# A change to a kernel

A Trainium2 kernel in Tile. Each change is traced through the code before it is run; then its result is given, and at the end why.

## The inputs

The reference program's inputs, by name, type and shape:

~~~text
x: float32 [2, 512, 1024]
ctx_4096: float32 [2, 1024, 1024]
g_xattn: float32 [1]
g_ffn: float32 [1]
L0_xattn_x1_scale: float32 [1]
L0_xattn_x1_zp: float32 [1]
L0_xattn_x2_scale: float32 [1]
L0_xattn_x2_zp: float32 [1]
L0_ffn_router_w: float32 [1024, 16]
L0_ffn_router_b: float32 [16]
L0_ffn_router_bias: float32 [16]
L0_ffn_ew1: float32 [16, 1024, 256]
L0_ffn_eb1: float32 [16, 256]
L0_ffn_ew2: float32 [16, 1024, 256]
L0_ffn_eb2: float32 [16, 256]
L0_ffn_ew3: float32 [16, 256, 1024]
L0_ffn_eb3: float32 [16, 1024]
L0_ffn_sw1: float32 [1024, 512]
L0_ffn_sb1: float32 [512]
L0_ffn_sw2: float32 [1024, 512]
L0_ffn_sb2: float32 [512]
L0_ffn_sw3: float32 [512, 1024]
L0_ffn_sb3: float32 [1024]
~~~

## The kernel

This version passes the check below. Parts that the changes do not touch are left out, as marked.

~~~python
from contextlib import ExitStack
import concourse.bass as bass
import concourse.tile as tile
from concourse import mybir
from concourse.bass import ds, ts
from concourse.masks import make_identity
from concourse._compat import with_exitstack
F32 = mybir.dt.float32
F32R = mybir.dt.float32r
BF16 = mybir.dt.bfloat16
U8 = mybir.dt.uint8
I32 = mybir.dt.int32
AF = mybir.ActivationFunctionType
ALU = mybir.AluOpType
AX = mybir.AxisListType
P = 128
D = 1024
KD = D // P
B = 2
S = 512
TB = S // P
NT = B * TB
E = 16
QC = 32
NQ = P // QC
G = 4
INTER = 256
EC = INTER // P
SC = 2 * INTER // P
NC = SC + 2 * EC
KH = KD // 2
EPS = 1e-5
PAD = 128
NSLAB = 17
NW2K = 7
LOWEST = -3.4028234663852886e38
LOADS = "x.1 x.3 c.0 c.1 x.2 c.2 c.3 c.4 c.5 c.6 c.7.0 c.7.1 w.1.1 x.4 b w.1.0 w.0.1 x.5 w.0.0"
START = """
# ... lines 39 to 75 left out
):
# ... lines 77 to 79 left out
    wide = ctx.enter_context(tc.tile_pool(name="wide", bufs=1))
    octs = ctx.enter_context(tc.tile_pool(name="octs", bufs=14))
    slabs = ctx.enter_context(tc.tile_pool(name="slabs", bufs=NSLAB))
    const = ctx.enter_context(tc.tile_pool(name="const", bufs=1))
    small = ctx.enter_context(tc.tile_pool(name="small", bufs=3))
    route = ctx.enter_context(tc.tile_pool(name="route", bufs=1))
    ps_mm = ctx.enter_context(tc.tile_pool(name="ps_mm", bufs=6, space=bass.MemoryType.PSUM))
    ps_tr = ctx.enter_context(tc.tile_pool(name="ps_tr", bufs=2, space=bass.MemoryType.PSUM))
    spill = ctx.enter_context(tc.tile_pool(name="spill", bufs=1, space=bass.MemoryType.DRAM))
    def slab(name, dtype, shape=(P, D)):
        return slabs.tile(list(shape), dtype, tag="slab", name=name)
    def octo(name, dtype, shape):
        return octs.tile(list(shape), dtype, tag="oct", name=name)
    zero = wide.tile([P, S], BF16, name="zero")
    ones = wide.tile([P, P], F32, name="ones")
    ident_b = wide.tile([P, P], BF16, name="ident_b")
    wide.tile([P, PAD], U8, name="pad")
    def bank(name, dtype=F32, shape=(P, 512)):
        return ps_mm.tile(list(shape), dtype, tag="mm", name=name)
    def tbank(name, dtype=F32, shape=(P, 512)):
        return ps_tr.tile(list(shape), dtype, tag="tr", name=name)
    sc_in = const.tile([P, 6], F32, name="sc_in")
    nc.sync.dma_start(sc_in, scal.partition_broadcast(P))
    X = [None] * NT
    x_after = [spill.tile([P, D], F32, name=f"x_after{t}") for t in range(NT)]
    h_dram = [spill.tile([P, KH, B * S], F32, name=f"h{n}") for n in ("shared", "routed")]
    h_all = [h_dram[c // SC][:, c % SC] for c in range(NC)]
    dq = [nc.sync]
    def load_x(t, parts=1):
        X[t] = slab(f"X{t}", F32)
        for h in range(parts):
            cols = ts(h, D // parts)
            dq[0].dma_start(X[t][:, cols], xf[ts(t, P), cols])
    mhalf = const.tile([P, 1], F32, name="mhalf")
    nc.vector.memset(mhalf, -0.5)
    warm = const.tile([P, 1], F32, name="warm")
    nc.scalar.activation(warm, mhalf, AF.Silu)
    ident = const.tile([P, P], F32, name="ident")
    make_identity(nc, ident)
    nc.scalar.copy(ident_b, ident)
    rs = const.tile([P, 4], F32, name="rs")
    nc.vector.reciprocal(rs, sc_in[:, 0:4])
    rs1, rs2 = rs[:, 0:1], rs[:, 2:3]
    nz = const.tile([P, 4], F32, name="nz")
    nc.vector.tensor_scalar(nz, sc_in[:, 0:4], -1.0, None, ALU.mult)
    z8 = const.tile([P, 4], U8, name="z8")
    nc.vector.tensor_copy(z8, sc_in[:, 0:4])
    zodd = const.tile([P, 4], F32, name="zodd")
    nc.vector.tensor_tensor(zodd, z8, sc_in[:, 0:4], ALU.is_equal)
    z1c, z2c, nz1, nz2 = sc_in[:, 1:2], sc_in[:, 3:4], nz[:, 1:2], nz[:, 3:4]
    def pick(eng):
        return {"act": nc.scalar, "dve": nc.vector, "pool": nc.gpsimd}[eng]
    def copy(eng, out, src):
        if eng == "act":
            nc.scalar.copy(out, src)
        else:
            pick(eng).tensor_copy(out, src)
    def centre(eng, out, q8, nz):
        if eng == "act":
            nc.scalar.activation(out, q8, AF.Identity, bias=nz)
        else:
            pick(eng).tensor_scalar(out, q8, nz, 1.0, ALU.add, ALU.mult)
    H = D // 2
    half = lambda h: ts(h, H)
# ... lines 144 to 147 left out
    def bn(t, h):
        if h == 0:
            st_[t] = small.tile([P, 2, 6], F32, name=f"st{t}", tag="st", bufs=4)
        nc.vector.bn_stats(st_[t][:, h, :], X[t][:, half(h)])
    def ag(t):
        mv_[t] = small.tile([P, 2], F32, name=f"mv{t}", tag="mv", bufs=4)
        nc.vector.bn_aggr(mv_[t], st_[t])
    def qa(t, eng):
        rb = [small.tile([P, 1], F32, name=f"{n}{t}", tag=n, bufs=4) for n in ("r", "qa", "qb")]
        ab_[t] = rb
        pick(eng).tensor_scalar(rb[0], mv_[t][:, 1:2], EPS, None, ALU.add)
    def qp(t):
        r = ab_[t][0]
        nc.gpsimd.tensor_tensor(r, r, mhalf, ALU.pow)
    def qr(t, eng):
        r, a, b = ab_[t]
        pick(eng).tensor_mul(a, r, rs1)
        pick(eng).tensor_scalar(b, mv_[t][:, 0:1], a, z1c, ALU.mult, ALU.subtract)
    def qn(t, eng):
        b = ab_[t][2]
        pick(eng).tensor_scalar(b, b, -1.0, None, ALU.mult)
    def q8(t, eng, h=None):
        if h in (0, None):
            q8_[t] = small.tile([P, D], U8, name=f"q8x{t}", tag="w2k", bufs=NW2K)
        a, b = ab_[t][1:]
        out, src = q8_[t][:, cols(h)], X[t][:, cols(h)]
        if eng == "act":
            nc.scalar.activation(out, src, AF.Identity, bias=b, scale=a)
        else:
            pick(eng).tensor_scalar(out, src, a, b, ALU.mult, ALU.subtract)
    def qc(t, eng, h=None):
        if h in (0, None):
            qx_[t] = small.tile([P, D], BF16, name=f"qx{t}", tag="w2k", bufs=NW2K)
        centre(eng, qx_[t][:, cols(h)], q8_[t][:, cols(h)], nz1)
    def qt(t, h=None):
        if h in (0, None):
            pq_[t] = tbank(f"pq{t}", BF16, (P, KD, P))
        for k in range(KD)[tiles(h)]:
            nc.tensor.transpose(pq_[t][:, k, :], qx_[t][:, ts(k, P)], ident_b)
    def qe(t, eng, h=None):
        copy(eng, qT[t // TB][:, t % TB, tiles(h)], pq_[t][:, tiles(h)])
    c8_, raws, qT, cq, acc = {}, {}, {}, {}, {}
    def c8(b, k, eng, h=None):
        if h in (0, None):
            c8_[b, k] = small.tile([P, D], U8, name=f"q8c{b}_{k}", tag="w2k", bufs=NW2K)
        out, src = c8_[b, k][:, cols(h)], raws[b, k][:, cols(h)]
        if eng == "act":
            nc.scalar.activation(out, src, AF.Identity, bias=z2c, scale=rs2)
        else:
            pick(eng).tensor_scalar(out, src, rs2, z2c, ALU.mult, ALU.add)
    def cc(b, k, eng, h=None):
        centre(eng, cq[b][k // KH][:, k % KH, cols(h)], c8_[b, k][:, cols(h)], nz2)
    def mm(t, k, h=None):
        b = t // TB
        if k == 0:
            acc[t] = [bank(f"at{t}_{h}") for h in range(2)]
        for h in range(2) if h is None else (h,):
            nc.tensor.matmul(
                acc[t][h], qT[b][:, t % TB, k, :], cq[b][k // KH][:, k % KH, half(h)], start=(k == 0), stop=(k == KD - 1)
            )
    sq_, md_, xn_, px_ = {}, {}, {}, {}
    def e(t, h):
        if h == 0:
            sq_[t] = [small.tile([P, 2], F32, name=f"{n}{t}", tag=n, bufs=4) for n in "sq"]
        xs = X[t][:, half(h)]
        nc.vector.scalar_tensor_tensor(
            xs, acc[t][h], cx_scale, xs, ALU.mult, ALU.add, accum_out=sq_[t][0][:, h : h + 1]
        )
    def sq(t, h):
        if h == 0:
            xn_[t] = slab(f"xn{t}", F32)
        s, q = sq_[t]
        nc.scalar.activation(
            xn_[t][:, half(h)], X[t][:, half(h)], AF.Square,
            bias=s[:, h : h + 1], scale=-float(H), accum_out=q[:, h : h + 1],
        )
    def fm(t, eng):
        s, eng = sq_[t][0], pick(eng)
        d = small.tile([P, 1], F32, name=f"d{t}", tag="d", bufs=4)
        eng.tensor_tensor(d, s[:, 0:1], s[:, 1:2], ALU.subtract)
        eng.tensor_scalar(d, d, d, H / 2.0, ALU.mult, ALU.mult)
        nm = small.tile([P, 1], F32, name=f"nm{t}", tag="nm", bufs=4)
        eng.tensor_scalar(nm, s[:, 0:1], s[:, 1:2], -1.0 / D, ALU.add, ALU.mult)
        md_[t] = nm, d
    def fc(t, eng):
        d = md_[t][1]
        pick(eng).tensor_scalar(d, sq_[t][1][:, 0:1], d, EPS * D * H * H, ALU.add, ALU.add)
    def fa(t, eng):
        d = md_[t][1]
        pick(eng).tensor_scalar(d, sq_[t][1][:, 1:2], d, 1.0 / (D * H * H), ALU.add, ALU.mult)
    def fr(t):
        d = md_[t][1]
        nc.gpsimd.tensor_tensor(d, d, mhalf, ALU.pow)
    def fn(t, h):
        nm, r = md_[t]
        nc.vector.tensor_scalar(xn_[t][:, half(h)], X[t][:, half(h)], nm, r, ALU.add, ALU.mult)
    def px(t, q, where="t"):
        px_[t, q] = (bank if where == "m" else tbank)(f"px{t}_{q}", F32, (P, 4, P))
        for k in range(4):
            nc.tensor.transpose(px_[t, q][:, k, :], xn_[t][:, ts(4 * q + k, P)], ident)
    def part(t):
        return slice(None), slice(None), ts(t % TB, P)
    def xh(t, q, eng):
        copy(eng, XH[t // TB][q][part(t)], px_[t, q])
    def xl(t, q):
        b, p = t // TB, part(t)
        nc.vector.tensor_tensor(XL[b][q][p], px_[t, q], XH[b][q][p].bitcast(F32), ALU.subtract)
    def xc(t, q):
        if not xs[1]:
            xs[1].extend(slab(f"xf1_{i}", F32, (P, 2, S)) for i in range(4))
        for i in range(2):
            nc.scalar.mul(xs[1][2 * q + i][:, :, ts(t % TB, P)], px_[t, q][:, ts(i, 2)], -1.0)
    def xd(t):
        nc.sync.dma_start(x_after[t], X[t])
    def ud(c, lo):
        nc.sync.dma_start(h_all[c][:, lo : lo + 256], sa_[c, lo])
    def split(raw, hi, lo):
        nc.scalar.copy(hi, raw)
        nc.vector.tensor_tensor(lo, raw, hi.bitcast(F32), ALU.subtract)
        return hi, lo
    def split_in_two(name, raw):
        return split(raw, *(slab(f"{name}{n}", F32R, tuple(raw.shape)) for n in "hl"))
    def split_in_one(name, raw):
        both = octo(name, F32R, (P, 2, *raw.shape[1:]))
        return split(raw, both[:, 0], both[:, 1])
    def load_up(name, w1, w2, c):
        raws = []
        for n, w in (("a", w1), ("b", w2)):
            raw = slab(f"{name}{n}{c}r", F32, (P, KD, P))
            dq[0].dma_start(raw, w(c))
            raws.append(raw)
        return raws
    def up_mm(name, c, b, w, lo=0, n=S, i=(0, 1)):
        cols = slice(lo, lo + n)
        got = []
        for i in i:
            p = bank(f"{name}p{c}_{b}_{lo}_{i}")[:, :n]
            wh, wl = w[i]
            for wx, xx, first, last in ((wh, XH, True, False), (wh, XL, False, False), (wl, XH, False, True)):
                for k in range(KD):
                    nc.tensor.matmul(
                        p, wx[:, k, :], xx[b][k // KH][:, k % KH, cols],
                        start=first and k == 0, stop=last and k == KD - 1,
                    )
            got.append(p)
        return got
    def temp(name, n=S):
        return small.tile([P, S], F32, name=name, tag="w2k", bufs=NW2K)[:, :n]
    def up_post(name, acc, b1, b2, n=S):
        sa = temp(name, n)
        nc.scalar.activation(sa, acc[0], AF.Silu, bias=b1)
        nc.vector.scalar_tensor_tensor(sa, acc[1], b2, sa, ALU.add, ALU.mult)
        return sa
    def prep_pair(name, wa, wb, W):
        lo, hi = slice(0, KH), slice(KH, KD)
        h, l = split_in_two(f"{name}a", wa)
        W["B11"], W["B21"] = (h[:, lo], l[:, lo]), (h[:, hi], l[:, hi])
        nc.vector.tensor_tensor(wa[:, lo], wa[:, lo], wb[:, lo], ALU.subtract)
        yield
        nc.vector.tensor_tensor(wb[:, lo], wb[:, hi], wb[:, lo], ALU.subtract)
        yield
        b22 = slab(f"{name}b22", F32R, (P, KD, P))
        W["B22"] = split(wb[:, hi], b22[:, lo], b22[:, hi])
        nc.vector.scalar_tensor_tensor(wb[:, hi], wa[:, lo], -1.0, wb[:, hi], ALU.mult, ALU.subtract)
        nc.vector.tensor_tensor(wa[:, hi], wa[:, hi], wb[:, hi], ALU.add)
        yield
        for n, t in (("32", wb), ("14", wa)):
            h, l = split_in_two(f"{name}t{n}", t)
            W[f"T{n[0]}"], W[f"T{n[1]}"] = (h[:, lo], l[:, lo]), (h[:, hi], l[:, hi])
            yield
    def pair(name, W, b1, b2, ci, gates=None, between=(), keep=()):
        pa, pb, pc = (bank(f"{name}{n}") for n in "ABC")
        between = iter(between)
        def product(p, a, w, first):
            (xh, xl), (wh, wl) = A[a], W[w]
            for x, w, f, l in ((xh, wh, first, False), (xl, wh, False, False), (xh, wl, False, True)):
                for k in range(KH):
                    nc.tensor.matmul(
                        p, w[:, k, :], x[:, k, :], start=f and k == 0, stop=l and k == KH - 1,
                        skip_group_check=not first,
                    )
        def meanwhile():
            for step in next(between, ()):
                step()
        def gated(silu, b):
            if gates is not None:
                nc.gpsimd.tensor_tensor(silu, silu, gates[:, ts(b, S)], ALU.mult)
        def done(h, silu, b):
            got = keep[0] if keep and b == 0 else h
            nc.vector.tensor_tensor(got, h, silu, ALU.mult)
            nc.sync.dma_start(h_all[ci][:, ts(b, S)], got)
        s1, s6, s7, s11 = (temp(f"{name}{n}") for n in ("s1", "s6", "s7", "s11"))
        product(pa, "A11", "B11", True)
        meanwhile()
        nc.scalar.copy(s1, pa)
        product(pb, "S2", "T2", True)
        meanwhile()
        nc.vector.scalar_tensor_tensor(s6, pb, b2, s1, ALU.add, ALU.add)
        product(pa, "A12", "B21", False)
        meanwhile()
        nc.scalar.activation(s11, pa, AF.Silu, bias=b1)
        gated(s11, 0)
        product(pb, "S3", "T3", False)
        meanwhile()
        nc.vector.scalar_tensor_tensor(s7, pb, b2, s1, ALU.add, ALU.add)
        product(pc, "S1", "T1", True)
        meanwhile()
        nc.vector.tensor_tensor(s7, pc, s7, ALU.add)
        product(pb, "A22", "T4", False)
        meanwhile()
        nc.vector.tensor_tensor(s1, pb, s1, ALU.add)
        nc.scalar.activation(s1, s1, AF.Silu, bias=b1)
        gated(s1, 1)
        done(s7, s1, 1)
        product(pc, "S4", "B22", False)
        meanwhile()
        nc.vector.tensor_tensor(s6, pc, s6, ALU.add)
        done(s6, s11, 0)
    def new_x(name):
        return [octo(f"{name}{q}", F32R, (P, KH, S)) for q in range(2)]
    XH, XL = [None] * B, [None] * B
    sw1c = lambda c: sw1[:, ts(c, P)].rearrange("(k p) n -> p k n", p=P)
    sw2c = lambda c: sw2[:, ts(c, P)].rearrange("(k p) n -> p k n", p=P)
    def load_w(c, i):
        wr.setdefault(c, {})[i] = slab(f"s{'ab'[i]}{c}r", F32, (P, KD, P))
        nc.sync.dma_start(wr[c][i], (sw1c, sw2c)[i](c))
    def load_c(b, k, h=None):
        if h in (0, None):
            if b == 0 or k < 6:
                if k % 2 == 0:
                    raws[b] = octo(f"cr{b}_{k}", F32, (P, 2, D))
                raws[b, k] = raws[b][:, k % 2]
            else:
                raws[b, k] = slab(f"cr{b}_{k}", F32)
        nc.sync.dma_start(raws[b, k][:, cols(h)], cx[b, ts(k, P), cols(h)])
    wsh = {}
    wr = {}
    NB = 2 * SC + 2 * E * EC
    br = const.tile([NB, P], F32, name="br")
    load_x(0, 2)
    for load in LOADS.split():
# ... lines 389 to 394 left out
        elif kind == "w":
            load_w(*at)
        else:
            nc.sync.dma_start(br, hbias)
    tg = const.tile([P, 2], F32, name="tg")
    nc.scalar.activation(tg, sc_in[:, 4:6], AF.Tanh)
    cx_scale = const.tile([P, 1], F32, name="cx_scale")
    nc.vector.tensor_mul(cx_scale, sc_in[:, 0:1], sc_in[:, 2:3])
    nc.vector.tensor_mul(cx_scale, cx_scale, tg[:, 0:1])
    tgf = tg[:, 1:2]
    bT = const.tile([P, NB], F32, name="bT")
    sb1c = lambda c: bT[:, c : c + 1]
    sb2c = lambda c: bT[:, SC + c : SC + c + 1]
    def sup_mm(c, b, lo=0, n=S, i=(0, 1)):
        return up_mm("s", c, b, wsh[c], lo, n, i)
    def sup_post(c, b, got, lo=0, n=S):
        h = up_post(f"sa{c}_{b}_{lo}", got, sb1c(c), sb2c(c), n)
        nc.sync.dma_start(h_all[c][:, b * S + lo : b * S + lo + n], h)
    nc.vector.memset(zero, 0.0)
    pz, pb_, up_, sa_ = [], [], {}, {}
    def kb(n):
        if not pz:
            pz.append(bank("pz"))
        for _ in range(n):
            nc.tensor.matmul(pz[0], zero[:, :P], zero, start=True, stop=True)
    def pb():
        pb_.append(tbank("pbt", F32, (P, NB)))
        nc.tensor.transpose(pb_[0], br, ident[:NB, :NB])
    def bt():
        nc.scalar.copy(bT, pb_[0])
    def wh(c, i, h, eng):
        if h == 0:
            both = octo(f"s{'ab'[i]}{c}", F32R, (P, 2, KD, P))
            wsh.setdefault(c, [None, None])[i] = both[:, 0], both[:, 1]
        copy(eng, wsh[c][i][0][:, ts(h, 4)], wr[c][i][:, ts(h, 4)])
    def wl(c, i, h, eng):
        (hi, lo), k = wsh[c][i], ts(h, 4)
        pick(eng).tensor_tensor(lo[:, k], wr[c][i][:, k], hi[:, k].bitcast(F32), ALU.subtract)
    def um(c, lo, i, p):
        if p == 0:
            up_[c, lo, i] = bank(f"sp{c}_{lo}_{i}")[:, :256]
        hi, lo_ = wsh[c][i]
        w, x = ((hi, XH), (hi, XL), (lo_, XH))[p]
        for k in range(KD):
            nc.tensor.matmul(
                up_[c, lo, i], w[:, k, :], x[0][k // KH][:, k % KH, lo : lo + 256],
                start=p == 0 and k == 0, stop=p == 2 and k == KD - 1,
            )
    def us(c, lo):
        sa_[c, lo] = temp(f"sa{c}_{lo}", 256)
        nc.scalar.activation(sa_[c, lo], up_[c, lo, 0], AF.Silu, bias=sb1c(c))
    def ug(c, lo):
        nc.vector.scalar_tensor_tensor(sa_[c, lo], up_[c, lo, 1], sb2c(c), sa_[c, lo], ALU.add, ALU.mult)
    def ld():
        for k in range(KD):
            load_c(1, k)
        load_x(6)
        load_x(7)
    def lw():
        nc.sync.dma_start(rwf[:, :, :E], rw.rearrange("(k p) e -> p k e", p=P))
        nc.sync.dma_start(rb4[:E], rvec[0:E].unsqueeze(1))
        nc.sync.dma_start(rbi, rvec[E : 2 * E].partition_broadcast(P))
    def lv():
        for i in range(2):
            load_w(2, i)
    rwf = const.tile([P, KD, QC], F32, name="rwf")
    rb4 = const.tile([P, 1], F32, name="rb4")
    rbi = const.tile([P, E], F32, name="rbi")
    tie_i = const.tile([P, E], I32, name="tie_i")
    tie = const.tile([P, E], F32, name="tie")
    lowest = const.tile([P, NT * E], F32, name="lowest")
    nc.gpsimd.memset(rb4, 0.0)
    nc.gpsimd.memset(rwf, 0.0)
    def rc():
        nc.gpsimd.memset(ones, 1.0)
        nc.gpsimd.iota(tie_i, pattern=[[-1, E]], base=E, channel_multiplier=0)
        nc.gpsimd.tensor_copy(tie, tie_i)
        nc.gpsimd.memset(lowest, LOWEST)
    def stage(b):
        qT[b] = octo(f"qT{b}", BF16, (P, TB, KD, P))
        cq[b] = [octo(f"cq{b}_{q}", BF16, (P, KH, D)) for q in range(2)]
    def lz():
        raw3.extend(load_up("s", sw1c, sw2c, 3))
    def pw():
        last = small.tile([P, 1], F32, name="last", tag="last", bufs=1)
        for t in (4, 6):
            nc.gpsimd.tensor_copy(last, xn_[t][:, D - 1 : D])
        xs[0].extend(router_x(0, nc.gpsimd))
    def xx(b):
        XH[b], XL[b] = new_x(f"XH{b}"), new_x(f"XL{b}")
# ... lines 485 to 488 left out
    def rt(name, shape=(P, NT, E), dtype=F32):
        full = shape == (P, NT, E)
        return route.tile(list(shape), dtype, name=name, tag="full" if full else name, bufs=8 if full else 1)
    def over(v, n=E):
        return v.unsqueeze(2).to_broadcast([P, NT, n])
    def router_x(b, eng):
        xs = []
        for i in range(4):
            x = slab(f"xf{b}_{i}", F32, (P, 2, S))
            eng.tensor_tensor(
                x, XH[b][i // 2][:, ts(i % 2, 2)].bitcast(F32), XL[b][i // 2][:, ts(i % 2, 2)].bitcast(F32), ALU.add
            )
            xs.append(x)
        return xs
    def router_logits(b, lT, xs, sign=1.0):
        pl = bank(f"pl{b}")
        for k in range(KD):
            q = k % NQ
            nc.tensor.matmul(
                pl[ts(q, QC)], rwf[:, k, :], xs[k // 2][:, k % 2], start=k < NQ, stop=k >= KD - NQ
            )
        lT.append(temp(f"lT{b}"))
        nc.scalar.activation(lT[b], pl, AF.Identity, bias=rb4, scale=sign)
    def router_turn(lT):
        logits = rt("logits")
        for b in range(B):
            plt = tbank(f"plt{b}", F32, (P, TB, NQ, QC))
            for t in range(TB):
                nc.tensor.transpose(plt[:, t], lT[b][:, ts(t, P)], ident)
            nc.vector.tensor_reduce(
                logits[:, ts(b, TB)], plt[:, :, :, :E].rearrange("p t q e -> p t e q"), AX.X, ALU.add
            )
        return logits
    def first_max(name, v, n):
        m = rt(f"{name}m", (P, NT))
        nc.vector.tensor_reduce(m, v, AX.X, ALU.max)
        o = rt(f"{name}o", (P, NT, n))
        nc.vector.tensor_tensor(o, v, over(m, n), ALU.is_equal)
        order = tie[:, E - n :].unsqueeze(1).to_broadcast([P, NT, n])
        nc.vector.tensor_mul(o, o, order)
        nc.vector.tensor_reduce(m, o, AX.X, ALU.max)
        nc.vector.tensor_tensor(o, order, over(m, n), ALU.is_equal)
        return o
    key = route.tile([P, E], F32, name="key")
    gate = route.tile([P, NT, E], F32, name="gate")
    n_chosen = route.tile([P, 1], I32, name="n_chosen")
    def choose(plt):
# ... lines 536 to 539 left out
        nc.scalar.activation(ex, ex, AF.Exp)
        sm = rt("sm", (P, NT))
        nc.vector.tensor_reduce(sm, ex, AX.X, ALU.add)
        nc.vector.reciprocal(sm, sm)
        score = rt("score")
        nc.vector.tensor_mul(score, ex, over(sm))
        nc.vector.tensor_add(score, score, rbi.unsqueeze(1).to_broadcast([P, NT, E]))
        low = lowest.rearrange("p (t e) -> p t e", e=E)
        gm = rt("gm", (P, NT, G))
        nc.vector.tensor_reduce(gm, score.rearrange("p t (g e) -> p t g e", g=G), AX.X, ALU.max)
        go = first_max("g1", gm, G)
        nc.vector.copy_predicated(gm, go.bitcast(I32), low[:, :, :G])
        go2 = first_max("g2", gm, G)
        nc.vector.tensor_add(go, go, go2)
        kept = rt("kept")
        nc.vector.tensor_copy(
            kept.rearrange("p t (g e) -> p t g e", g=G), go.unsqueeze(3).to_broadcast([P, NT, G, E // G])
        )
        masked = rt("masked")
        nc.vector.tensor_copy(masked, low)
        nc.vector.copy_predicated(masked, kept.bitcast(I32), score)
        sel = first_max("e1", masked, E)
        nc.vector.copy_predicated(masked, sel.bitcast(I32), low)
        sel2 = first_max("e2", masked, E)
        nc.vector.tensor_add(sel, sel, sel2)
        nc.vector.tensor_mul(gate, score, sel)
        return sel
    def count(sel):
        pcn = tbank("pcn", F32, (P, NT, E))
        nc.tensor.matmul(pcn, ones, sel, start=True, stop=True)
        cnt = rt("cnt", (P, E))
        nc.vector.tensor_reduce(cnt, pcn.rearrange("p t e -> p e t"), AX.X, ALU.add)
        nc.vector.tensor_scalar(cnt, cnt, 0.0, None, ALU.is_gt)
        nc.vector.tensor_mul(key, cnt, tie)
        n = rt("n", (P, 1))
        nc.vector.tensor_reduce(n, cnt, AX.X, ALU.add)
        nc.vector.tensor_copy(n_chosen, n)
    def next_expert(j):
        m = rt(f"m{j}", (P, 1))
        nc.vector.tensor_reduce(m, key, AX.X, ALU.max)
        ei = rt(f"ei{j}", (P, 1), I32)
        nc.vector.tensor_scalar(ei, m, -1.0, float(E), ALU.mult, ALU.add)
        oh = rt(f"oh{j}", (P, E))
        nc.vector.tensor_scalar(oh, tie, m, None, ALU.is_equal)
        nc.vector.scalar_tensor_tensor(key, key, m, key, ALU.is_lt, ALU.mult)
        gj = rt(f"gj{j}")
        nc.vector.tensor_mul(gj, gate, oh.unsqueeze(1).to_broadcast([P, NT, E]))
        gv = rt(f"gv{j}", (P, NT))
        nc.vector.tensor_reduce(gv, gj, AX.X, ALU.add)
        bs = rt(f"bs{j}", (P, 2, EC, E))
        nc.vector.tensor_mul(
            bs, bT[:, 2 * SC :].rearrange("p (w e c) -> p w c e", w=2, c=EC),
            oh.unsqueeze(1).unsqueeze(1).to_broadcast([P, 2, EC, E]),
        )
        bv = rt(f"bv{j}", (P, 2, EC))
        nc.vector.tensor_reduce(bv, bs, AX.X, ALU.add)
        return dq[0].value_load(ei[0:1, 0:1], min_val=0, max_val=E - 1), gv, bv
    def expert_up(e):
        return [(lambda c, w=w: w[ds(e, 1), :, ts(c, P)].rearrange("o (k p) n -> p (o k) n", p=P)) for w in (ew1, ew2)]
    manual = ctx.enter_context(ExitStack())
    manual.enter_context(tc.manual_schedule())
    for step in START.split():
        name, *args = step.split(".")
        do[name](*(int(a) if a.isdigit() else a for a in args))
    W = {n: {} for n in range(NC)}
    prep = [None]
    def begin(n, raws):
        prep[0] = prep_pair(f"b{n}", *raws, W[n])
        next(prep[0])
    def go():
        next(prep[0], None)
    got = sup_mm(0, 1, 0, 256)
    begin(3, raw3)
    go()
    go()
    go()
    sup_post(0, 1, got, 0, 256)
    go()
    lT = []
    for b in range(B):
        router_logits(b, lT, xs[b], (1.0, -1.0)[b])
    plt = router_turn(lT)
    got = sup_mm(0, 1, 256, 256)
    sel = choose(plt)
    sup_post(0, 1, got, 256, 256)
    got1 = sup_mm(1, 1, i=(0,))
    count(sel)
    got1 += sup_mm(1, 1, i=(1,))
    chosen = [next_expert(j) for j in range(2)]
    a11, a12, a21, a22 = xs[0][:2], xs[0][2:], xs[1][:2], xs[1][2:]
    s1, s2, s3, s4 = a22, a11, a21, a12
    A = {"A11": (XH[0][0], XL[0][0]), "A12": (XH[0][1], XL[0][1]), "A22": (XH[1][1], XL[1][1])}
    def add_x(out, p):
        for i in range(2):
            nc.gpsimd.dma_start(out[i], p[i], accum_op=ALU.add)
    def split_x(name, src):
        hi, lo = A[name] = [octo(f"{name}{n}", F32R, (P, KH, S)) for n in "hl"]
        for i in range(2):
            split(src[i], hi[:, ts(i, 2)], lo[:, ts(i, 2)])
    add_x(s1, a21)
    add_x(s3, a11)
    add_x(s2, s1)
    add_x(s4, s2)
    split_x("S2", s2)
    sup_post(1, 1, got1)
    split_x("S3", s3)
    got2 = sup_mm(2, 1)
    sup_post(2, 1, got2)
    g_row = [spill.tile([B * S], F32, name=f"g_row{j}") for j in range(2)]
    gates = [None] * 2
    raws_up = {}
    def load_block(n):
        j, c = divmod(n - SC, EC)
        raws_up[n] = load_up(f"e{j}", *expert_up(chosen[j][0]), c)
    def load_gates(j):
        gates[j] = slab(f"gates{j}", F32)
        nc.sync.dma_start(gates[j], g_row[j].partition_broadcast(P))
    load_block(SC)
    for j in range(2):
        nc.sync.dma_start(g_row[j].rearrange("(t p) -> p t", p=P), chosen[j][1])
    gt = rt("gt", (P, 2, NT))
    for j in range(2):
        nc.vector.tensor_scalar(gt[:, j], chosen[j][1], tgf, None, ALU.mult)
    def expert_row(w, e, c=None):
        if c is None:
            return w[ds(e, 1), :].rearrange("o d -> (o d)").partition_broadcast(P)
        return w[ds(e, 1), ts(c, P), :].rearrange("o p d -> (o p) d")
    rows, sums = {}, {}
    def load_shared_row():
        rows["s"] = slab("rows", F32)
        nc.sync.dma_start(rows["s"], sb3.partition_broadcast(P))
    def shared_row():
        nc.scalar.mul(rows["s"], rows["s"], tgf)
    def load_rows(h):
        rows[h] = slab(f"row{h}", F32, (P, 2, H))
        for j in range(2):
            nc.sync.dma_start(rows[h][:, j], expert_row(eb3, chosen[j][0])[:, half(h)])
    def sum_rows(h, t):
        u = sums[h, t] = temp(f"u{h}_{t}")
        nc.scalar.mul(u, rows[h][:, 0], gt[:, 0, t : t + 1])
        nc.vector.scalar_tensor_tensor(u, rows[h][:, 1], gt[:, 1, t : t + 1], u, ALU.mult, ALU.add)
    def add_sum(h, t):
        nc.gpsimd.dma_start(x_after[t][:, half(h)], sums[h, t], accum_op=ALU.add)
    f = lambda fn, *a, **k: (lambda: fn(*a, **k))
    pair("s3", W[3], sb1c(3), sb2c(3), 3, None, (
        [f(split_x, "S1", s1)],
        [f(split_x, "S4", s4), f(load_rows, 0)],
        [f(lambda: begin(SC, raws_up[SC]))],
        [go],
        [go],
        [go, f(load_block, SC + 1), f(load_gates, 0)],
        [go],
    ))
    def in_oct(name, dtype=F32):
        b = octo(name, dtype, (P, KH, S))
        return [b[:, 0:2], b[:, 2:4]]
    def in_slabs(name, dtype=F32):
        return [slab(f"{name}{i}", dtype, (P, 2, S)) for i in range(2)]
    def h_part(routed, b, i):
        return h_dram[routed][:, ts(i, 2), ts(b, S)]
    def w3_part(routed, h, i):
        if routed:
            return ew3[ds(chosen[i][0], 1), :, half(h)].rearrange("o (k p) d -> p (o k) d", p=P)
        return sw3[ts(i, 2 * P), half(h)].rearrange("(k p) d -> p k d", p=P)
    R, HI, LO = {}, {}, {}
    def fetch(name, part, *at, buf=in_oct, parts=(0, 1)):
        if parts[0] == 0:
            R[name] = buf(f"r{name}")
        for i in parts:
            nc.sync.dma_start(R[name][i], part(*at, i))
    def add_part(name, part, *at, parts=(0, 1)):
        for i in parts:
            nc.gpsimd.dma_start(R[name][i], part(*at, i), accum_op=ALU.add)
    def high(name, buf=in_oct, parts=(0, 1)):
        if parts[0] == 0:
            HI[name] = buf(f"{name}h", F32R)
        for i in parts:
            nc.scalar.copy(HI[name][i], R[name][i])
    def low(name, buf=in_oct, parts=(0, 1)):
        if parts[0] == 0:
            LO[name] = buf(f"{name}l", F32R)
        for i in parts:
            nc.vector.tensor_tensor(LO[name][i], R[name][i], HI[name][i].bitcast(F32), ALU.subtract)
    def scaled(name, src, by, buf=in_oct):
        R[name] = buf(f"r{name}")
        for i in range(2):
            nc.scalar.mul(R[name][i], R[src][i], by)
    def less(name, p, q, at):
        R[name] = R[at]
        for i in range(2):
            nc.vector.tensor_tensor(R[name][i], R[p][i], R[q][i], ALU.subtract)
    def down_mm(p, t, a, b, first, cl=slice(None)):
        for k in range(KH):
            (ah, al), (bh, bl) = ((m[k // 2][:, k % 2] for m in (HI[n], LO[n])) for n in (a, b))
            for i, (x, w) in enumerate(((ah, bh), (ah, bl), (al, bh))):
                nc.tensor.matmul(
                    p, x[:, ts(t, P)], w[:, cl], start=first and k == 0 and i == 0, stop=k == KH - 1 and i == 2,
                    skip_group_check=not first,
                )
    def down_load(t):
        X[t] = slab(f"Y{t}", F32)
        nc.sync.dma_start(X[t], x_after[t])
    def add_row(t):
        nc.gpsimd.dma_start(X[t], rows["s"], accum_op=ALU.add)
    def down_add(p, t, h, store, cl=None):
        cl = half(h) if cl is None else slice(h * H + cl.start, h * H + cl.stop)
        nc.vector.scalar_tensor_tensor(X[t][:, cl], p, tgf, X[t][:, cl], ALU.mult, ALU.add)
        if store:
            nc.sync.dma_start(of[ts(t, P), cl], X[t][:, cl])
    def before_last():
        fetch("A11", h_part, 0, 0, buf=in_slabs)
        fetch("B11", w3_part, 0, 0, buf=in_slabs)
    between = {n: [[] for _ in range(7)] for n in range(SC, NC)}
    for n in range(SC, NC - 1):
        between[n][0].append(f(lambda n=n: begin(n + 1, raws_up[n + 1])))
        for k in (1, 2, 3, 4):
            between[n][k].append(go)
        if n + 2 < NC:
            between[n][5].append(f(load_block, n + 2))
    steps = [between[n][k] for n in range(SC, NC) for k in range(7)]
    summed = [7 * n + k for n in range(3) for k in ((5, 5, 6, 6) if n == 0 else (1, 3, 5, 5, 6, 6))]
    for n, k in enumerate(summed):
        steps[k].append(f(sum_rows, *divmod(n, NT)))
        steps[k + 1].append(f(add_sum, *divmod(n, NT)))
    steps[8].append(f(load_rows, 1))
    steps[17].append(load_shared_row)
    steps[19].append(before_last)
    last = between[NC - 1]
    one, two = (0,), (1,)
    last[0] += [f(fetch, "B12", w3_part, 0, 1, buf=in_slabs)]
    last[0] += [shared_row]
    last[1] += [f(high, "A11"), f(low, "A11", in_slabs, one)]
    last[2] += [f(low, "A11", in_slabs, two), f(high, "B11", parts=one)]
    last[3] += [f(low, "B11", in_slabs, one), f(scaled, "nS3", "A11", -1.0), f(add_part, "nS3", h_part, 0, 1)]
    last[3] += [f(fetch, "B21", w3_part, 1, 0), f(fetch, "A12", h_part, 1, 0, parts=one)]
    last[4] += [f(high, "B11", parts=two), f(low, "B11", in_slabs, two)]
    last[5] += [f(high, "A12", parts=one), f(low, "A12", parts=one), f(fetch, "B22", w3_part, 1, 1, buf=in_slabs)]
    last[6] += [f(high, "B21"), f(low, "B21", parts=one)]
    def load_last_a12():
        nc.sync.dma_start(R["A12"][1][:, 0], h_all[NC - 2][:, ts(0, S)])
    last[4].append(load_last_a12)
    for n in range(SC, NC):
        j, c = divmod(n - SC, EC)
        bv = chosen[j][2]
        if c == 0 and j == 1:
            load_gates(1)
        keep = []
        if n == NC - 1:
            last[4].append(lambda: keep.append(R["A12"][1][:, 1]))
        pair(f"b{n}", W[n], bv[:, 0, c : c + 1], bv[:, 1, c : c + 1], n, gates[j], between[n], keep)
    def product(p, a, b, first, post, meanwhile):
        for t, steps in zip(range(TB), meanwhile):
            down_mm(p[t], t, a, b, first)
            post(t)
            for step in steps:
                step()
    high("A12", parts=two)
    low("A12", parts=two)
    scaled("S2", "nS3", 1.0)
    add_part("S2", h_part, 1, 1)
    for t in range(TB):
        down_load(t)
        add_row(t)
    pa = [tbank(f"pa{t}") if t < 2 else bank(f"pa{t}") for t in range(TB)]
    pb = [bank(f"pb{t}") for t in range(TB)]
    product(pa, "A11", "B11", True, lambda t: nc.scalar.copy(pb[t], pa[t]), (
        [f(low, "B21", parts=two), f(less, "T1", "B12", "B11", "B11")],
        [f(less, "nT3", "B12", "B22", "B12")],
        [f(less, "T2", "B22", "T1", "B22"), f(high, "T2", parts=one)],
        [f(low, "T2", parts=one), f(high, "T2", parts=two), f(low, "T2", parts=two)],
    ))
    fetch("A22", h_part, 1, 1)
    fetch("S1", h_part, 0, 1)
    add_part("S1", h_part, 1, 1)
    product(pa, "A12", "B21", False, lambda t: down_add(pa[t], t, 0, True), (
        [f(high, "S2"), f(low, "S2", parts=one)],
        [f(low, "S2", parts=two), f(scaled, "S4", "S2", -1.0), f(add_part, "S4", h_part, 1, 0)],
        [f(high, "nS3"), f(low, "nS3", in_slabs, one)], [f(low, "nS3", in_slabs, two)],
    ))
    product(pb, "S2", "T2", False, lambda t: down_add(pb[t], t, 1, False), (
        [f(high, "nT3"), f(low, "nT3", parts=one)], [f(low, "nT3", parts=two)],
        [f(less, "T4", "B21", "T2", "B21")], [f(high, "T4"), f(low, "T4", parts=one)],
    ))
    for t in range(TB, NT):
        down_load(t)
        add_row(t)
    fetch("B22b", w3_part, 1, 1)
    product(pb, "nS3", "nT3", False, lambda t: down_add(pb[t], TB + t, 1, False), (
        [f(low, "T4", parts=two)], [f(high, "A22"), f(low, "A22", parts=one)], [f(low, "A22", parts=two)],
        [f(high, "S1"), f(low, "S1", parts=one)],
    ))
    product(pb, "A22", "T4", False, lambda t: down_add(pb[t], TB + t, 0, True), (
        [f(low, "S1", parts=two), f(high, "T1")], [f(low, "T1", parts=one)], [f(low, "T1", parts=two)],
        [f(high, "S4"), f(low, "S4", parts=one)],
    ))
    pc = [tbank(f"pc{t}") if t < 2 else bank(f"pc{t}") for t in range(TB)]
    product(pc, "S1", "T1", True, lambda t: down_add(pc[t], TB + t, 1, True), (
        [f(low, "S4", parts=two), f(high, "B22b")], [f(low, "B22b", parts=one)], [f(low, "B22b", parts=two)], [],
    ))
    product(pc, "S4", "B22b", False, lambda t: down_add(pc[t], t, 1, True), [[]] * (TB - 1))
    for cl in (slice(0, 256), slice(256, 512)):
        down_mm(pc[TB - 1][:, cl], TB - 1, "S4", "B22b", False, cl)
        down_add(pc[TB - 1][:, cl], TB - 1, 1, True, cl)
    manual.close()
    def attention_exact(b):
        cqs = []
        for k in range(KD):
            if k % 2 == 0:
                two = octo(f"cg{b}_{k}", F32, (P, 2, D))
            c = two[:, k % 2]
            dq[0].dma_start(c, cx[b, ts(k, P), :])
            c8_[b, k] = small.tile([P, D], U8, name=f"q8g{b}_{k}", tag="w2k", bufs=NW2K)
            nc.vector.tensor_scalar(c8_[b, k], c, rs2, z2c, ALU.mult, ALU.add)
            nc.vector.tensor_scalar(c, c8_[b, k], z2c, None, ALU.subtract)
            cqs.append(c)
        xx(b)
        for t in range(b * TB, b * TB + TB):
            load_x(t)
            for h in range(2):
# ... lines 859 to 863 left out
            q8(t, "dve")
            q = slab(f"qy{t}", F32)
            nc.vector.tensor_scalar(q, q8_[t], z1c, None, ALU.subtract)
            qyT = slab(f"qyT{t}", F32, (P, KD, P))
            for h in range(2):
                pt = tbank(f"pqy{t}_{h}", F32, (P, 4, P))
                for k in range(4):
                    nc.tensor.transpose(pt[:, k, :], q[:, ts(4 * h + k, P)], ident)
                nc.scalar.copy(qyT[:, ts(h, 4), :], pt)
            acc[t] = [bank(f"ay{t}_{h}") for h in range(2)]
            for k in range(KD):
                for h in range(2):
                    nc.tensor.matmul(
                        acc[t][h], qyT[:, k, :], cqs[k][:, half(h)], start=(k == 0), stop=(k == KD - 1)
                    )
            for h in range(2):
# ... lines 880 to 885 left out
            for h in range(2):
                fn(t, h)
                px(t, h)
                xh(t, h, "act")
                xl(t, h)
    def mlp(name, n, up, down, b1, b2, row, scale):
        bb = slab(f"{name}bias", F32)
        dq[0].dma_start(bb, row)
        for t in range(NT):
            nc.vector.scalar_tensor_tensor(X[t], bb, scale(t), X[t], ALU.mult, ALU.add)
        for c in range(n):
            w = [split_in_one(f"{name}w{i}_{c}", raw) for i, raw in enumerate(load_up(name, *up, c))]
            h = slab(f"{name}h{c}", F32)
            for b in range(B):
                sa = up_post(f"{name}sa{c}_{b}", up_mm(name, c, b, w), b1(c), b2(c))
                nc.vector.tensor_copy(h[:, ts(b, S)], sa)
            hh, hl = split_in_one(f"{name}hs{c}", h)
            raw = slab(f"{name}d{c}", F32)
            dq[0].dma_start(raw, down(c))
            wh, wl = split_in_one(f"{name}ds{c}", raw)
            for t in range(NT):
                for i in range(2):
# ... lines 908 to 943 left out
_OUTS = [((2, 512, 1024), "float32")]
# ... lines 945 to 963 left out
def kernel(**inputs):
# ... lines 965 to 971 left out
    for n, a in enumerate(_pack(inputs)):
        a = _np.ascontiguousarray(a)
        arrays[f"in_{n}_dram"] = a
        args.append(nc.dram_tensor(f"in_{n}_dram", a.shape, _mybir.dt.from_np(a.dtype), kind="ExternalInput").ap())
    for i, (shape, dtype) in enumerate(_OUTS):
        dt = _mybir.dt.from_np(_np.dtype(dtype))
        args.append(nc.dram_tensor(f"out_{i}_dram", shape, dt, kind="ExternalOutput").ap())
# ... lines 979 to 981 left out
    got = tuple(r.results[0][f"out_{i}_dram"] for i in range(len(_OUTS)))
    return got[0]
~~~

## The check

Each version is built for the chip and then run in the instruction-level simulator with its race detector on. The run must end, and the outputs must be finite and agree with the reference within bounds. A version can fail by a data race, a semaphore race, a deadlock, NaN or inf, wrong values, a read of memory that it has not written, or a refusal by the build. The simulator fills memory that was never written with NaN and refuses most reads of bytes that still belong to an earlier tile. Tile gives a tile its slot at its first write; tiles of one tag take their slots in the order in which the code first writes them, while other ready work may be reordered; a deadlock over slots is found when the kernel is built.

## Change 1, to the kernel above

~~~diff
--- before.py
+++ after.py
@@ -315,17 +315,26 @@
             h, l = split_in_two(f"{name}t{n}", t)
             W[f"T{n[0]}"], W[f"T{n[1]}"] = (h[:, lo], l[:, lo]), (h[:, hi], l[:, hi])
             yield
-    def pair(name, W, b1, b2, ci, gates=None, between=(), keep=()):
-        pa, pb, pc = (bank(f"{name}{n}") for n in "ABC")
+    def half_product(p, a, w, first):
+        (xh, xl), (wh, wl) = A[a], w
+        for x, w, f, l in ((xh, wh, first, False), (xl, wh, False, False), (xh, wl, False, True)):
+            for k in range(KH):
+                nc.tensor.matmul(
+                    p, w[:, k, :], x[:, k, :], start=f and k == 0, stop=l and k == KH - 1,
+                    skip_group_check=not first,
+                )
+    W = {n: {} for n in range(NC)}
+    firsts = {}
+    def first_product(n):
+        pa, pb, pc = firsts[n] = [bank(f"b{n}{i}") for i in "ABC"]
+        half_product(pa, "A11", W[n]["B11"], True)
+        return lambda: nc.scalar.copy(pb, pa)
+    def pair(n, b1, b2, gates=None, between=(), keep=()):
+        pa, pb, pc = firsts[n]
         between = iter(between)
-        def product(p, a, w, first):
-            (xh, xl), (wh, wl) = A[a], W[w]
-            for x, w, f, l in ((xh, wh, first, False), (xl, wh, False, False), (xh, wl, False, True)):
-                for k in range(KH):
-                    nc.tensor.matmul(
-                        p, w[:, k, :], x[:, k, :], start=f and k == 0, stop=l and k == KH - 1,
-                        skip_group_check=not first,
-                    )
+        def product(p, a, w, first=False):
+            half_product(p, a, W[n][w], first)
+            meanwhile()
         def meanwhile():
             for step in next(between, ()):
                 step()
@@ -335,32 +344,28 @@
         def done(h, silu, b):
             got = keep[0] if keep and b == 0 else h
             nc.vector.tensor_tensor(got, h, silu, ALU.mult)
-            nc.sync.dma_start(h_all[ci][:, ts(b, S)], got)
-        s1, s6, s7, s11 = (temp(f"{name}{n}") for n in ("s1", "s6", "s7", "s11"))
-        product(pa, "A11", "B11", True)
-        meanwhile()
-        nc.scalar.copy(s1, pa)
-        product(pb, "S2", "T2", True)
-        meanwhile()
-        nc.vector.scalar_tensor_tensor(s6, pb, b2, s1, ALU.add, ALU.add)
-        product(pa, "A12", "B21", False)
-        meanwhile()
+            nc.sync.dma_start(h_all[n][:, ts(b, S)], got)
+        s1, s6, s7, s11 = (temp(f"b{n}{i}") for i in ("s1", "s6", "s7", "s11"))
+        product(pb, "S2", "T2")
+        nc.scalar.activation(s6, pb, AF.Identity, bias=b2)
+        product(pa, "A12", "B21")
         nc.scalar.activation(s11, pa, AF.Silu, bias=b1)
         gated(s11, 0)
-        product(pb, "S3", "T3", False)
-        meanwhile()
-        nc.vector.scalar_tensor_tensor(s7, pb, b2, s1, ALU.add, ALU.add)
+        product(pb, "S3", "T3")
+        nc.scalar.activation(s7, pb, AF.Identity, bias=b2)
         product(pc, "S1", "T1", True)
-        meanwhile()
         nc.vector.tensor_tensor(s7, pc, s7, ALU.add)
-        product(pb, "A22", "T4", False)
-        meanwhile()
-        nc.vector.tensor_tensor(s1, pb, s1, ALU.add)
-        nc.scalar.activation(s1, s1, AF.Silu, bias=b1)
+        product(pb, "A22", "T4")
+        nc.scalar.activation(s1, pb, AF.Silu, bias=b1)
         gated(s1, 1)
         done(s7, s1, 1)
-        product(pc, "S4", "B22", False)
-        meanwhile()
+        if n + 1 < NC:
+            copy_first = first_product(n + 1)
+            meanwhile()
+            copy_first()
+        else:
+            meanwhile()
+        product(pc, "S4", "B22")
         nc.vector.tensor_tensor(s6, pc, s6, ALU.add)
         done(s6, s11, 0)
     def new_x(name):
@@ -601,7 +606,6 @@
     for step in START.split():
         name, *args = step.split(".")
         do[name](*(int(a) if a.isdigit() else a for a in args))
-    W = {n: {} for n in range(NC)}
     prep = [None]
     def begin(n, raws):
         prep[0] = prep_pair(f"b{n}", *raws, W[n])
@@ -643,7 +647,11 @@
     split_x("S2", s2)
     sup_post(1, 1, got1)
     split_x("S3", s3)
-    got2 = sup_mm(2, 1)
+    got2 = sup_mm(2, 1, i=(0,))
+    copy_first = first_product(3)
+    nc.tensor.matmul(firsts[3][1], zero[:, :P], zero, start=True, stop=True)
+    copy_first()
+    got2 += sup_mm(2, 1, i=(1,))
     sup_post(2, 1, got2)
     g_row = [spill.tile([B * S], F32, name=f"g_row{j}") for j in range(2)]
     gates = [None] * 2
@@ -657,37 +665,45 @@
     load_block(SC)
     for j in range(2):
         nc.sync.dma_start(g_row[j].rearrange("(t p) -> p t", p=P), chosen[j][1])
-    gt = rt("gt", (P, 2, NT))
-    for j in range(2):
-        nc.vector.tensor_scalar(gt[:, j], chosen[j][1], tgf, None, ALU.mult)
     def expert_row(w, e, c=None):
         if c is None:
             return w[ds(e, 1), :].rearrange("o d -> (o d)").partition_broadcast(P)
         return w[ds(e, 1), ts(c, P), :].rearrange("o p d -> (o p) d")
-    rows, sums = {}, {}
-    def load_shared_row():
-        rows["s"] = slab("rows", F32)
-        nc.sync.dma_start(rows["s"], sb3.partition_broadcast(P))
-    def shared_row():
-        nc.scalar.mul(rows["s"], rows["s"], tgf)
-    def load_rows(h):
-        rows[h] = slab(f"row{h}", F32, (P, 2, H))
+    PR = 67
+    rowsets = {}
+    def load_rows():
+        g, e = rowsets["G"], rowsets["E"] = [slab(f"{n}rows", F32) for n in "GE"]
+        nc.gpsimd.memset(g, 0.0)
+        nc.gpsimd.memset(e, 0.0)
+        for q in range(3):
+            nc.gpsimd.memset(g[32 * q : 32 * q + 1], 1.0)
+        row = lambda v, n: v[n : n + 65 : 32]
+        nc.sync.dma_start(row(e, 0), sb3.partition_broadcast(3))
         for j in range(2):
-            nc.sync.dma_start(rows[h][:, j], expert_row(eb3, chosen[j][0])[:, half(h)])
-    def sum_rows(h, t):
-        u = sums[h, t] = temp(f"u{h}_{t}")
-        nc.scalar.mul(u, rows[h][:, 0], gt[:, 0, t : t + 1])
-        nc.vector.scalar_tensor_tensor(u, rows[h][:, 1], gt[:, 1, t : t + 1], u, ALU.mult, ALU.add)
-    def add_sum(h, t):
-        nc.gpsimd.dma_start(x_after[t][:, half(h)], sums[h, t], accum_op=ALU.add)
+            nc.sync.dma_start(row(g, j + 1), g_row[j].partition_broadcast(3))
+            nc.sync.dma_start(row(e, j + 1), eb3[ds(chosen[j][0], 1), :].rearrange("o d -> (o d)").partition_broadcast(3))
+    def split_rows(n, low):
+        raw = rowsets[n]
+        both = rowsets[n] = slab(f"{n}both", F32R)
+        cl = half(0) if n == "D" else slice(None)
+        nc.scalar.copy(both[:PR, cl], raw[:PR, cl])
+        l = slice(low, low + 3)
+        nc.vector.tensor_tensor(both[l, cl], raw[l, cl], both[l, cl].bitcast(F32), ALU.subtract)
+    def less_rows():
+        e = rowsets["E"]
+        d = rowsets["D"] = slab("Drows", F32)
+        nc.vector.tensor_tensor(d[:PR, half(0)], e[:PR, half(0)], e[:PR, half(1)], ALU.subtract)
+    def bias_mm(p, t, h, cl=slice(None)):
+        e = rowsets["D"][:PR, half(0)] if h == 2 else rowsets["E"][:PR, half(h)]
+        nc.tensor.matmul(p, rowsets["G"][:PR, ts(t, P)], e[:, cl], start=False, stop=False, skip_group_check=True)
     f = lambda fn, *a, **k: (lambda: fn(*a, **k))
-    pair("s3", W[3], sb1c(3), sb2c(3), 3, None, (
+    pair(3, sb1c(3), sb2c(3), None, (
         [f(split_x, "S1", s1)],
-        [f(split_x, "S4", s4), f(load_rows, 0)],
         [f(lambda: begin(SC, raws_up[SC]))],
+        [f(split_x, "S4", s4)],
         [go],
         [go],
-        [go, f(load_block, SC + 1), f(load_gates, 0)],
+        [go, f(load_block, SC + 1), f(load_gates, 0), load_rows],
         [go],
     ))
     def in_oct(name, dtype=F32):
@@ -739,8 +755,6 @@
     def down_load(t):
         X[t] = slab(f"Y{t}", F32)
         nc.sync.dma_start(X[t], x_after[t])
-    def add_row(t):
-        nc.gpsimd.dma_start(X[t], rows["s"], accum_op=ALU.add)
     def down_add(p, t, h, store, cl=None):
         cl = half(h) if cl is None else slice(h * H + cl.start, h * H + cl.stop)
         nc.vector.scalar_tensor_tensor(X[t][:, cl], p, tgf, X[t][:, cl], ALU.mult, ALU.add)
@@ -757,17 +771,12 @@
         if n + 2 < NC:
             between[n][5].append(f(load_block, n + 2))
     steps = [between[n][k] for n in range(SC, NC) for k in range(7)]
-    summed = [7 * n + k for n in range(3) for k in ((5, 5, 6, 6) if n == 0 else (1, 3, 5, 5, 6, 6))]
-    for n, k in enumerate(summed):
-        steps[k].append(f(sum_rows, *divmod(n, NT)))
-        steps[k + 1].append(f(add_sum, *divmod(n, NT)))
-    steps[8].append(f(load_rows, 1))
-    steps[17].append(load_shared_row)
+    steps[12] += [f(split_rows, "G", 64), less_rows]
+    steps[13] += [f(split_rows, "E", 32), f(split_rows, "D", 32)]
     steps[19].append(before_last)
     last = between[NC - 1]
     one, two = (0,), (1,)
     last[0] += [f(fetch, "B12", w3_part, 0, 1, buf=in_slabs)]
-    last[0] += [shared_row]
     last[1] += [f(high, "A11"), f(low, "A11", in_slabs, one)]
     last[2] += [f(low, "A11", in_slabs, two), f(high, "B11", parts=one)]
     last[3] += [f(low, "B11", in_slabs, one), f(scaled, "nS3", "A11", -1.0), f(add_part, "nS3", h_part, 0, 1)]
@@ -786,9 +795,11 @@
         keep = []
         if n == NC - 1:
             last[4].append(lambda: keep.append(R["A12"][1][:, 1]))
-        pair(f"b{n}", W[n], bv[:, 0, c : c + 1], bv[:, 1, c : c + 1], n, gates[j], between[n], keep)
-    def product(p, a, b, first, post, meanwhile):
+        pair(n, bv[:, 0, c : c + 1], bv[:, 1, c : c + 1], gates[j], between[n], keep)
+    def product(p, a, b, first, post, meanwhile, bias=None):
         for t, steps in zip(range(TB), meanwhile):
+            if bias:
+                bias_mm(p[t], bias[0] * TB + t, bias[1])
             down_mm(p[t], t, a, b, first)
             post(t)
             for step in steps:
@@ -799,7 +810,6 @@
     add_part("S2", h_part, 1, 1)
     for t in range(TB):
         down_load(t)
-        add_row(t)
     pa = [tbank(f"pa{t}") if t < 2 else bank(f"pa{t}") for t in range(TB)]
     pb = [bank(f"pb{t}") for t in range(TB)]
     product(pa, "A11", "B11", True, lambda t: nc.scalar.copy(pb[t], pa[t]), (
@@ -815,29 +825,29 @@
         [f(high, "S2"), f(low, "S2", parts=one)],
         [f(low, "S2", parts=two), f(scaled, "S4", "S2", -1.0), f(add_part, "S4", h_part, 1, 0)],
         [f(high, "nS3"), f(low, "nS3", in_slabs, one)], [f(low, "nS3", in_slabs, two)],
-    ))
+    ), (0, 0))
     product(pb, "S2", "T2", False, lambda t: down_add(pb[t], t, 1, False), (
         [f(high, "nT3"), f(low, "nT3", parts=one)], [f(low, "nT3", parts=two)],
         [f(less, "T4", "B21", "T2", "B21")], [f(high, "T4"), f(low, "T4", parts=one)],
     ))
     for t in range(TB, NT):
         down_load(t)
-        add_row(t)
     fetch("B22b", w3_part, 1, 1)
     product(pb, "nS3", "nT3", False, lambda t: down_add(pb[t], TB + t, 1, False), (
         [f(low, "T4", parts=two)], [f(high, "A22"), f(low, "A22", parts=one)], [f(low, "A22", parts=two)],
         [f(high, "S1"), f(low, "S1", parts=one)],
-    ))
+    ), (1, 1))
     product(pb, "A22", "T4", False, lambda t: down_add(pb[t], TB + t, 0, True), (
         [f(low, "S1", parts=two), f(high, "T1")], [f(low, "T1", parts=one)], [f(low, "T1", parts=two)],
         [f(high, "S4"), f(low, "S4", parts=one)],
-    ))
+    ), (1, 2))
     pc = [tbank(f"pc{t}") if t < 2 else bank(f"pc{t}") for t in range(TB)]
     product(pc, "S1", "T1", True, lambda t: down_add(pc[t], TB + t, 1, True), (
         [f(low, "S4", parts=two), f(high, "B22b")], [f(low, "B22b", parts=one)], [f(low, "B22b", parts=two)], [],
     ))
-    product(pc, "S4", "B22b", False, lambda t: down_add(pc[t], t, 1, True), [[]] * (TB - 1))
+    product(pc, "S4", "B22b", False, lambda t: down_add(pc[t], t, 1, True), [[]] * (TB - 1), (0, 1))
     for cl in (slice(0, 256), slice(256, 512)):
+        bias_mm(pc[TB - 1][:, cl], TB - 1, 1, cl)
         down_mm(pc[TB - 1][:, cl], TB - 1, "S4", "B22b", False, cl)
         down_add(pc[TB - 1][:, cl], TB - 1, 1, True, cl)
     manual.close()
~~~

### Trace

1. Hunks in order.
- H1: `half_product`, `first_product` (three "mm" banks at the call), `W` moved up; `pair` takes its banks from `firsts[n]`.
- H2: `pb` is seeded by `nc.scalar.copy(pb, pa)` and accumulated with `start=False`; the next pair's first product is issued inside the current pair.
- H3: old `W` line removed.
- H4: `sup_mm(2, 1)` split around `first_product(3)`, a zero matmul into `firsts[3][1]`, and the copy.
- H5: `gt`, `sum_rows`, `add_sum` removed; new `load_rows`, `split_rows`, `less_rows`, `bias_mm`; slabs G, E, D.
- H6 to H9: `add_row` removed; `steps[12]`, `steps[13]`; `bias` argument on the down products.

2. Written-bits of the seeded `pb`. The Trainium skill, "PSUM — Partial Sum Buffer", states that ScalarE writes leave the bits alone, and a matmul without the first flag adds only where a bit is set. Pair 3's `pb` gets `start=True` zeros over all 128 by 512 elements, so its bits are set. For n = 4..7 `pb` is a fresh tile on a reused bank. Earlier full-bank writers (`half_product`, N = 512) leave all bits set; a bank whose last start-write was 256 wide (`sup_mm(0, 1, 256, 256)`) would have half clear. Since then banks were taken by got1 (2), got2[0], A3, B3, got2[1], C3, so such a bank has probably been rewritten. Slot choice is not printed; this remains a possible wrong-value risk.

3. Algebra of `pair`. `pb` = P1 + S2T2, `s6` = that + b2; then + S3T3 gives `s7`; then + A22T4 gives `Silu(pb + b1)`. The old code added `s1` = P1 separately at each place, so the sums are equal. `meanwhile` count: five products, one in the middle branch, one last product: 7, matching the tuples.

4. Prep timing. `prep_pair` has five yields: B11/B21, the subtraction, B22, T3/T2, T1/T4. For n ≥ 4: `begin(n + 1)` at 0, `go` at 1..4, complete before `first_product(n + 1)`. In pair 3: `begin` at 1, `go` at 3 and 4, then `first_product(4)` needs only B11, set in `begin`; `go` at 5 and 6 finish T before pair 4. `split_x("S1")` at index 0 precedes the S1 product (fourth); `split_x("S4")` at index 2 precedes the last. `first_product(3)` needs `A["A11"]` and `W[3]["B11"]`, both defined earlier.

5. "mm" slots, bufs 6. Around H4 the live banks are got2[0], A3, B3, got2[1]: 4, with got1 already consumed by `sup_post(1, 1, got1)`. C3 is created before got2[1] but written later; slots go by first write. At the end of pair n: A_n and B_n have had their last reads issued, C_n is live, A and B of n+1 arrive: at most 5. If `pz` still holds one, 6. No cycle follows.

6. `load_rows`, partitions. `g[32*q : 32*q+1]` for q = 0, 1, 2 is one partition at 0, 32, 64, quadrant starts. `row(v, n) = v[n : n+65 : 32]`: n=0 gives 0, 32, 64; n=1 gives 1, 33, 65; n=2 gives 2, 34, 66; three rows each, matching `partition_broadcast(3)`. This is dim 0 with a step of 32 partitions as a DMA destination. The Trainium skill, "SBUF — State Buffer", restricts dim 0 to a one-row step for compute engines; its DMA warning concerns non-leading dims stepping partitions. About a leading step of 32 for a DMA the Trainium skill does not say. A refusal, or conservative overlap tracking, stays open. The memsets of 0.0 cover all 128 partitions, so rows 3..31 and 35..63 are written zeros. Memset then memset then DMA on the same tile are write-after-write pairs in one tile's access history, which Tile tracks. `g_row[j]` is written just after `load_block(SC)`, before pair 3.

7. `split_rows`. G, low 64: rows 0..66 hold hi, then `both[64:67]` becomes raw − hi = lo. E and D, low 32: rows 32..34 become lo. The contraction over 67 rows gives Ghi·Ehi (0..2) + Ghi·Elo (32..34) + Glo·Ehi (64..66). The `tensor_tensor` has both SBUF inputs starting at the same partition (64 or 32), three partitions long, and the output is in place at F32R, as `split` writes F32R `lo`. `steps[12]` is pair 5, index 5: `less_rows` reads raw E, since E is split only at `steps[13]`. D raw is written on `[:67, half(0)]` and read only there; `Dboth` likewise; `bias_mm` with h == 2 reads that region only. No unwritten bytes are read.

8. F32R matmul with K = 67: lhsT `[67, 128]`, rhs `[67, 512]` or `[67, 256]`, start partition 0, output 128 partitions in one bank. Even free sizes; nothing printed forbids a contraction below 128.

9. Bias placement, with β(t, h) = sb3 + g0·eb3_0 + g1·eb3_1 on half h, later scaled by `tgf` in `down_add`, as the old `gt` and `shared_row` did.
- Tiles 0..3, half 0: `pa` gets (0, 0), after `nc.scalar.copy(pb[t], pa[t])`, so `pb` excludes it. Correct.
- Tiles 4..7, half 1: `pb` gets β(4+t, 1) before `down_add(pb[t], TB+t, 1)`; the later `pc` adds none at that point.
- Tiles 4..7, half 0: `pb` still holds β(4+t, 1); D adds E0 − E1, net β(4+t, 0).
- Tiles 0..3, half 1: the `pb` read had no bias yet; `pc` gets (0, 1) for t = 0..2 after its first read, and t = 3 in two 256-column pieces, `e[:, cl]` matching.
Each `bias_mm` into `pa` or `pc` lands on bits set by the `start=True` product; the `pb[t]` seeding is itself unchanged, but the banks' history changed: they were last used by full-width pair products, bits set.

10. Slab slots, NSLAB 17. New slabs: G and E raw from pair 3 index 5 to `steps[12]`/`steps[13]`; at pair 5 Gboth, Drows, Eboth, Dboth; three stay live to the end. Old: row0, row1 and one shared row live through the down phase, so the end phase grows by 2. Peak estimate at pair 7: gates1 (1), W7 slabs (a h, l, b22, t32 h, l, t14 h, l: 7), raw A11 (2), B11 (2), B12 (2), low A11 (2), later low B11 (2), B22 (2), plus 3. At index 0 to 1: 1 + 7 + 6 + 3 = 17, and low A11 part one is needed at index 1: 18? W7's t32 pair holds T3 and T2, free after the third product; a h/l hold B11 and B21, free after the second product (A12·B21), which precedes `meanwhile` index 1 now that B11 runs in pair 6. So 2 free, 15, plus low A11 gives 17 by index 2; T3 done frees 2; low B11 gives 17 by index 4 while raw A11 is released after `scaled` at index 3 (15); t14 frees after the fifth product; B22 adds 2. During pair 6, index 5 (`before_last`): W7 7, b22 of W6 1, gates 1, three rows, four fetched: 16. At pair 5: W6 7, W5 remainder up to 3, raws of block 7 2, gates 1, G, E 2, Gboth, Drows: t14 of W5 is free by index 5, giving 15, then Eboth, Dboth 17 less released G. Down phase: Y0..3, three rows, B11, B12, B22 raws 6, low A11 and B11 4 = 17; low nS3 needs 2 after low A11 and B11 are released by the first product. Y4..7 follow nT3 and S2·T2. The count is tight but fits; the waiting writes depend on earlier-issued matmuls.

11. Removed waits: `add_sum` on `x_after` and `add_row` on `X[t]`; `down_load` still depends on the `xd` write and `down_add` on the load.

12. Weighing. No certain fault was found. Open risks, in order met: refusal of the partition-stepped DMA or the K = 67 matmul, a slab deadlock at exactly 17, cleared bits under a seeded `pb`. The riskiest new access is the `start=False` product onto the copied `pb`, closed for pair 3 by `nc.tensor.matmul(firsts[3][1], zero[:, :P], zero, start=True, stop=True)` and for later pairs by full-width earlier writers. The forecast is a pass.

Verdict before the run: it passes the check (chance of passing: 62 in 100).

### Result

The version passed the check. It also gave the right result on a Trainium2 chip.

## Why change 1 passed

A near version read memory that it had not written, or went out of bounds:

~~~text
RuntimeError: Attempt to read data for sbuf tensor Drows_2043 (id: 293) accessed memory that's potentially conflicting with
  - b4t14l_1849 (line 90, id: 270)
~~~

From that version to this one (the hunks that bear on the fault; 4 others are left out):

~~~diff
--- before.py
+++ after.py
@@ -678,16 +678,16 @@
         for q in range(3):
             nc.gpsimd.memset(g[32 * q : 32 * q + 1], 1.0)
-        for q in range(3):
-            for j in range(2):
-                nc.sync.dma_start(g[32 * q + 1 + j : 32 * q + 2 + j], g_row[j].unsqueeze(0))
-                nc.sync.dma_start(e[32 * q + 1 + j : 32 * q + 2 + j], eb3[ds(chosen[j][0], 1), :])
-            nc.sync.dma_start(e[32 * q : 32 * q + 1], sb3.unsqueeze(0))
+        row = lambda v, n: v[n : n + 65 : 32]
+        nc.sync.dma_start(row(e, 0), sb3.partition_broadcast(3))
+        for j in range(2):
+            nc.sync.dma_start(row(g, j + 1), g_row[j].partition_broadcast(3))
+            nc.sync.dma_start(row(e, j + 1), eb3[ds(chosen[j][0], 1), :].rearrange("o d -> (o d)").partition_broadcast(3))
     def split_rows(n, low):
         raw = rowsets[n]
         both = rowsets[n] = slab(f"{n}both", F32R)
-        nc.scalar.copy(both[:PR], raw[:PR])
-        nc.vector.tensor_tensor(
-            both[low : low + 3], raw[low : low + 3], both[low : low + 3].bitcast(F32), ALU.subtract
-        )
+        cl = half(0) if n == "D" else slice(None)
+        nc.scalar.copy(both[:PR, cl], raw[:PR, cl])
+        l = slice(low, low + 3)
+        nc.vector.tensor_tensor(both[l, cl], raw[l, cl], both[l, cl].bitcast(F32), ALU.subtract)
     def less_rows():
         e = rowsets["E"]
~~~

The easiest place to break is the D slab. `less_rows` writes only `d[:PR, half(0)]`, which is 67 partitions by 512 of the 1024 columns of `Drows`. Columns 512 to 1023 are never written under that name. `split_rows` serves G, E and D alike, and the line `cl = half(0) if n == "D" else slice(None)` confines both its ScalarE copy and its VectorE subtract to the written half. `bias_mm` with `h == 2` reads `rowsets["D"][:PR, half(0)]` and nothing wider.

The near version had no `cl`. Its `nc.scalar.copy(both[:PR], raw[:PR])` read all 1024 columns of `Drows`, and the upper 512 still belonged to an earlier tenant of the "slab" tag. The message names the pair of tiles: a read of `Drows_2043` conflicting with `b4t14l_1849`, the low half of block 4's `t14` split. It names no instruction; the copy is likely the one, being the first full-width read of `Drows`. The rule is the check's: it refuses most reads of bytes that still belong to an earlier tile. G and E are safe at full width because `memset(g, 0.0)` and `memset(e, 0.0)` cover them whole. The stray columns of `Dboth` are read by no line outside `split_rows`, so harm on a chip looks unlikely (not run).

The trace in hindsight. Step 7 decided it: D is written and read only on `[:67, half(0)]`. These two slips changed nothing. Step 1's "H6 to H9" should end at H10, since the diff has ten hunks. In step 10, "three stay live to the end" does not hold for `Dboth`, whose last reader is the `bias_mm` of the "A22", "T4" product, and the old shared row did not live through the whole down phase either: it ended with the last `add_row`, before the "nS3" product. Up to there the growth of 2, from 1 to 3, holds. The count "1 + 7 + 6 + 3 = 17" is right for index 0, since W7's `a` pair is free only after the A12·B21 product, which comes before the steps of index 1. Step 2 guessed slot history; step 6 left builder behaviour open. The result settles, for build, simulator and this chip run: the step-32 DMA destination, the 67-row matmul, the slab fit, the seeded `pb` bits.

To carry over. When one helper is applied to several tiles of a shared tag, compare the columns it reads with the columns each tile's producer wrote under that name; a half-written tile in a reused slot still holds the earlier tile's bytes.
